# A change to a kernel

A Trainium2 kernel in raw Bass. Each change is traced through the code before it is run; then its result is given, and at the end why.

## The inputs

The reference program's inputs, by name, type and shape:

~~~text
x: float32 [64, 128, 128]
ctx_512: float32 [64, 120, 64]
L0_xattn_Wq: float32 [128, 128]
L0_xattn_Wkv: float32 [256, 64]
L0_xattn_Wo: float32 [128, 128]
L0_ffn_Wr: float32 [8, 128]
L0_ffn_br: float32 [8]
L0_ffn_W1: float32 [8, 512, 128]
L0_ffn_b1: float32 [8, 512]
L0_ffn_W2: float32 [8, 128, 512]
L0_ffn_b2: float32 [8, 128]
L1_xattn_ln1_g: float32 [128]
L1_xattn_ln1_b: float32 [128]
L1_xattn_ln2_g: float32 [128]
L1_xattn_ln2_b: float32 [128]
L1_xattn_a1_wq: float32 [16, 128, 32]
L1_xattn_a1_wk: float32 [16, 128, 32]
L1_xattn_a1_wv: float32 [16, 128, 32]
L1_xattn_a1_li1_w: float32 [512, 128]
L1_xattn_a1_li1_b: float32 [128]
L1_xattn_a1_lnx_g: float32 [128]
L1_xattn_a1_lnx_b: float32 [128]
L1_xattn_a1_lny_g: float32 [128]
L1_xattn_a1_lny_b: float32 [128]
L1_xattn_a1_ln3_g: float32 [128]
L1_xattn_a1_ln3_b: float32 [128]
L1_xattn_a1_li2_w: float32 [128, 512]
L1_xattn_a1_li2_b: float32 [512]
L1_xattn_a1_li3_w: float32 [512, 128]
L1_xattn_a1_li3_b: float32 [128]
L1_xattn_a2_wq: float32 [16, 128, 32]
L1_xattn_a2_wk: float32 [16, 64, 32]
L1_xattn_a2_wv: float32 [16, 64, 32]
L1_xattn_a2_li1_w: float32 [512, 128]
L1_xattn_a2_li1_b: float32 [128]
L1_xattn_a2_lnx_g: float32 [128]
L1_xattn_a2_lnx_b: float32 [128]
L1_xattn_a2_lny_g: float32 [64]
L1_xattn_a2_lny_b: float32 [64]
L1_xattn_a2_ln3_g: float32 [128]
L1_xattn_a2_ln3_b: float32 [128]
L1_xattn_a2_li2_w: float32 [128, 512]
L1_xattn_a2_li2_b: float32 [512]
L1_xattn_a2_li3_w: float32 [512, 128]
L1_xattn_a2_li3_b: float32 [128]
L1_ffn_router_w: float32 [128, 64]
L1_ffn_w1: float32 [64, 128, 128]
L1_ffn_w2: float32 [64, 64, 128]
~~~

## The kernel

This version passes the check below. Parts that the changes do not touch are left out, as marked.

~~~python
import concourse.bass as bass
from concourse import mybir
from contextlib import ExitStack
F32 = mybir.dt.float32
BF16 = mybir.dt.bfloat16
I32 = mybir.dt.int32
U32 = mybir.dt.uint32
ALU = mybir.AluOpType
ACT = mybir.ActivationFunctionType
AX = mybir.AxisListType
P = 128
TOK = 128
CTX = 120
LAT = 64
HEADS = 16
NG = 4
# ... lines 17 to 19 left out
E1, TOPK, CAP, I1 = 64, 4, 128, 64
SCALE = float(D1) ** -0.5
EPS = 1e-5
def positive(n):
    return not isinstance(n, int) or n > 0
class Unit:
    def __init__(self, base, i, per, r):
        self.base, self.i, self.per, self.r = base, i, per, r
    def count(self, each, k=0):
        return self.i * (self.per * each) + ((self.base + self.r) * each + k)
    def shift(self, d):
        return Unit(self.base, self.i, self.per, self.r + d)
def build_program(nc, t, out, NB=64):
    NTOK = NB * TOK
    TILES0 = NB + E0
# ... lines 35 to 37 left out
    CROWS = TOPK * NTOK
    xn0_d = nc.dram_tensor("xn0_d", (NTOK + P, P), F32).ap()
    y0_d = nc.dram_tensor("y0_d", (NTOK, P), F32).ap()
    list0_d = nc.dram_tensor("list0_d", (SLOTS0, 1), I32).ap()
    xn1_d = nc.dram_tensor("xn1_d", (NTOK, P), F32).ap()
    list1_d = nc.dram_tensor("list1_d", (SLOTS1, 2), F32).ap()
    c_d = nc.dram_tensor("c_d", (CROWS, P), F32).ap()
    y127_d = nc.dram_tensor("y127_d", (E1, P), F32).ap()
    ctx = ExitStack()
    with ctx:
        def sb(name, shape, dt=F32):
            return ctx.enter_context(nc.sbuf_tensor(name, shape, dt))
        def sem(name):
            return ctx.enter_context(nc.semaphore(name))
        xres = sb("xres", [P, NB, P])
        ctx_sb = sb("ctx_sb", [CTX, NB, LAT])
        pover = sb("pover", [P, NB, E1])
        big = sb("big", [P, 12288])
# ... lines 56 to 62 left out
        ident = cst[:, 0:128]
# ... lines 64 to 90 left out
        kT = sb("kT", [P, 512])
        kbd = sb("kbd", [P, NG, 512])
        v_all = sb("vS", [P, 1024 + 32])
        vS = v_all[:, 0:1024].rearrange("p (a w) -> p a w", a=2)
        prob = sb("prob", [P, 2, 512])
        pT = sb("pT", [P, 2, 512])
        pTm = sb("pTm", [P, 2, 512])
# ... lines 98 to 100 left out
        oT = sb("oT", [P, 2, 512])
# ... lines 102 to 127 left out
        i8 = sb("i8", [P, 8], U32)
# ... lines 129 to 135 left out
        oh4 = sb("oh4", [P, TOPK, E1])
        oh4s = sb("oh4s", [P, TOPK, E1])
# ... lines 138 to 141 left out
        pos = sb("pos", [P, E1])
        posw = sb("posw", [P, E1])
        over = sb("over", [P, E1])
        dest_f = sb("dest_f", [P, 4])
        dest = sb("dest", [P, 2, 4], U32)
# ... lines 147 to 156 stand in the diff
        silu = pTm[:, 1, :].rearrange("p (b d) -> p b d", d=P)[:, 0:2, :]
        glu = pTm[:, 1, :].rearrange("p (b d) -> p b d", d=P)[:, 2:4, :]
        h0, h0T = prob, pT
        ylast = oT[:, :, :].rearrange("p a (b d) -> p (a b) d", d=P)
        mp = oT[0:1, :, :].rearrange("p a b -> p (a b)")[:, 0:TILES0 * 7].rearrange("p (j e) -> p j e", e=7)
        mp2 = prob[0:1, :, :].rearrange("p a b -> p (a b)")[:, 0:TILES0 * 7].rearrange("p (j e) -> p j e", e=7)
        nt_i = sb("nt_i", [1, E0], I32)
        nt_f = sb("nt_f", [1, E0])
        ends = sb("ends", [1, E0])
        etile, stile, btile = (rS[0:1, at:at + TILES0] for at in (0, P, 2 * P))
        etile_i = sb("etile_i", [1, TILES0], I32)
        base_i = sb("base_i", [1, TILES0], I32)
        kT2 = pTm
        pTb = kbd
# ... lines 171 to 186 stand in the diff
        obank, dbank = bank[4], bank[5]
        m0, m1 = bank[6], bank[7]
        s_const = sem("s_const")
        s_load0 = sem("s_load0")
        s_load = sem("s_load")
# ... lines 192 to 241 left out
        s_ids = [sem(f"s_ids{k}") for k in range(RING)]
        s_idx = sem("s_idx")
# ... lines 244 to 246 left out
        s_htr, s_hT = sem("s_htr"), sem("s_hT")
        s_yps, s_y = sem("s_yps"), sem("s_y")
        s_ysc = [sem(f"s_ysc{k}") for k in range(RING)]
        s_w1 = sem("s_w1")
        s_l1 = sem("s_l1")
        s_sil = sem("s_sil")
# ... lines 253 to 262 stand in the diff
        class Work:
            def __init__(self, i, per, off, first, a, base):
                self.i, self.per, self.off, self.first, self.a, self.base = i, per, off, first, a, base
                self.slot, self.ring = off % 2, off % 4
                self.bs = first % 2
                self.batch = i * 2 + first
                self.T = CTX if a or not base else TOK
                self.rk = LAT if a or not base else P
            def n(self, each, k=0):
                return self.i * (self.per * each) + ((self.base + self.off) * each + k)
# ... lines 273 to 276 left out
            def gb(self, each, k=0):
                return self.i * (2 * each) + ((self.base + self.first) * each + k)
            def pair(self, each):
                return self.i * each + self.first // 2 * each
        NPAIR = NB // 2
        def pipeline_a(eng, half, before_loop=None):
            def fixed(p):
                return lambda d: Work(0, 2, p + d, p + d, 0, 0) if 0 <= p + d < NB else None
# ... lines 285 to 288 left out
        def pipeline_b(eng, half):
# ... lines 290 to 293 left out
            def fixed(p):
                def at(d):
# ... lines 296 to 304 left out
        def ring_rounds(eng, n, step, after):
            for j in range(n):
                step(j // RING, j % RING, j < n - 1)
            after(n // RING - 1)
        def earlier(i, k, d):
            return not isinstance(i, int) or i * RING + k >= d
# ... lines 311 to 314 left out
        def _(sp):
# ... lines 316 to 322 left out
            for dst, name in ((wqT0, "wqT0"), (wkvT0, "wkvT0"), (woT0, "woT0"), (wrT0, "wrT0"),
                              (rw1, "router")):
                sp.dma_start(dst[:, :], t[name]).then_inc(s_load0, 16)
            sp.dma_start(br0[:, :], t["br0"].partition_broadcast(P)).then_inc(s_load0, 16)
            def load_rest():
                sp.dma_start(xres[:, FIRST:NB, :], x_v[:, FIRST:NB, :]).then_inc(s_x[1], 16)
                sp.dma_start(ctx_sb[:, FIRST:NB, :], c_v[:, FIRST:NB, :]).then_inc(s_x[1], 16)
            def load_layer1():
                for a in range(2):
                    for n, dst in (("wq", wq), ("wk", wk), ("wv", wv), ("li1", li1), ("li2", li2),
                                   ("li3", li3), ("b2c", b2c)):
                        rows = LAT if (a == 1 and n in ("wk", "wv")) else P
                        sp.dma_start(dst[a][0:rows, :], t[f"{n}{a}"]).then_inc(s_load, 16)
                    for n, dst in (("li1b", li1b), ("li3b", li3b), ("g_ln", g_ln), ("b_ln", b_ln)):
                        sp.dma_start(dst[a][:, :], t[f"{n}{a}"].partition_broadcast(P)).then_inc(s_load, 16)
                    for k, n in enumerate(("lnxg", "lnxb", "lnyg", "lnyb", "ln3g", "ln3b")):
                        rows = LAT if (a == 1 and n.startswith("lny")) else P
                        sp.dma_start(cols[0:rows, a, k:k + 1], t[f"{n}{a}"]).then_inc(s_load, 16)
            def start_lists():
                sp.wait_ge(s_const, 48)
                sp.wait_ge(s_made, 2)
                rows = SLOTS0 // P
                list0_rows = list0_d.rearrange("(r q) o -> r (q o)", q=P)
                for at in range(0, rows, P):
                    n = min(P, rows - at)
                    sp.dma_start(list0_rows[at:at + n, :], padlist0[0:n, :]).then_inc(s_init, 16)
                list1_v = list1_d.rearrange("(p e) c -> p (e c)", e=E1)
                sp.dma_start(list1_v, padlist1[:, :].bitcast(F32)).then_inc(s_init, 16)
                sp.dma_start(xn0_d[NTOK:NTOK + P, :], zeros[:, :]).then_inc(s_init, 16)
# ... lines 352 to 356 left out
            c_rows = c_d.rearrange("(n p a) d -> n p a d", p=P, a=4)
            zeros4 = zeros[:, :].unsqueeze(1).to_broadcast([P, 4, P])
            n_c = CROWS // (4 * P)
            def store_xn(v, dst):
                sp.wait_ge(s_xn, v.gb(1, 1))
                sp.nop(nofuse=True)
                sp.dma_start(dst[bass.ds(v.batch * P, P), :], xnS[:, v.bs, :])\
                    .then_inc(s_xnd[v.bs], 16)
            def half_a(at):
                if at(0) and isinstance(at(0).i, int) and at(0).off < 4:
                    (start_lists, load_rest, load_layer1, load_experts0)[at(0).off]()
                if at(0):
                    sp.dma_start(c_rows[at(0).batch], zeros4).then_inc(s_c0, 16)
                if at(-3):
                    store_xn(at(-3), xn0_d)
            pipeline_a(sp, half_a)
            for s in range(2):
                sp.wait_ge(s_sc[s], 16 * (NB // 2))
            sp.wait_ge(s_map, 1)
            def tile_ids(i, k, more):
# ... lines 377 to 385 stand in the diff
            sp.wait_ge(s_y, TILES0)
            sp.dma_start(w1_1, t["w1_1"]).then_inc(s_w1, 16)
            sp.dma_start(w2_1, t["w2_1"]).then_inc(s_w1, 16)
            def half_b(at):
                y, t3 = at(4), at(-3)
                if y and y.a == 0:
                    if positive(n := y.b(1, -1)):
                        sp.wait_ge(s_x2, n)
                        sp.nop(nofuse=True)
                    sp.dma_start(yb[:, y.bs, :], y0_d[bass.ds(y.batch * P, P), :])\
                        .then_inc(s_y0[y.bs], 16)
                if t3 and t3.a:
                    store_xn(t3, xn1_d)
            pipeline_b(sp, half_b)
            for s in range(2):
                sp.wait_ge(s_sc1[s], 64 * (NB // 2))
            sp.dma_start(list1[:, 0:E1, :], list1_d.rearrange("(p e) c -> p e c", e=E1))\
                .then_inc(s_l1, 16)
            def store_last(i, k, more):
                sp.wait_ge(s_yl, i * RING + k + 1)
                sp.nop(nofuse=True)
                sp.dma_start(y127_d[bass.ds(i * RING + k, 1), :], ylast[127:128, k, :])\
                    .then_inc(s_yld[k], 16)
# ... lines 409 to 418 stand in the diff
                    sp.nop(nofuse=True)
                sp.dma_start(cb[k].rearrange("p (k d) -> p k d", k=TOPK),
                             c_v4[bass.ds((i * RC + k) * P, P), :, :]).then_inc(s_cld[k], 16)
            def store_out(i, k):
                sp.wait_ge(s_fin, i * RC + k + 1)
                sp.nop(nofuse=True)
                sp.dma_start(out[bass.ds((i * RC + k) * P, P), :], outS[:, k, :])\
                    .then_inc(s_out[k], 16)
            for k in range(RC):
                load_c(0, k)
            for i in range(NB // RC - 1):
                for k in range(RC):
                    store_out(i, k)
                    load_c(i + 1, k)
# ... lines 433 to 439 stand in the diff
        @block.tensor
        def _(pe):
            mm, tr = nc.tensor.matmul, nc.tensor.transpose
            def router_logits(v, b, w, n):
                pe.wait_ge(s_xnT, v.gb(1, 1))
                mm(b[:, 0:n], xnT[:, :], w[:, :], start=True, stop=True).then_inc(s_lgps, 1)
            def router_counts(v, b, n):
                pe.wait_ge(s_mask, v.gb(1, 1))
                mm(b[:, 0:n], ltri[:, :], mask_b[:, 0:n], start=True, stop=True)
                mm(b[:, n:2 * n], onesb[:, :], mask_b[:, 0:n], start=True, stop=True)\
# ... lines 450 to 453 left out
            def score_rows_a(u):
# ... lines 455 to 457 left out
                for k in range(2):
                    if positive(n := u.n(2, k - 1)):
# ... lines 460 to 495 left out
            def half_a(at):
# ... lines 497 to 501 left out
                if h:
# ... lines 503 to 505 left out
                    tr(m0[0:LAT, P:P + CTX], cS[:, :], ident[0:CTX, 0:CTX]).then_inc(s_ht, 1)
                if t3:
                    pe.wait_ge(s_xn, t3.n(1, 1))
                    tr(m0[:, 256:384], xnS[:, t3.bs, :], ident).then_inc(s_xnt, 1)
# ... lines 510 to 523 left out
                if u:
# ... lines 525 to 527 left out
                    tr(obank[:, 0:P], nm, ident).then_inc(s_anmt, 1)
# ... lines 529 to 548 left out
            def tokens_in(u, q):
                k, i = u.r % RING, u.i + u.r // RING
                pe.wait_ge(s_g[k], u.base * 2 + i * 16 + 16)
                if positive(n := u.count(1, -1)):
                    pe.wait_ge(s_gT, n)
                tr(bank[q][:, 0:P], xg[:, k, :], ident).then_inc(s_gt, 1)
# ... lines 555 to 557 left out
            def hidden_t0(u, q):
                pe.wait_ge(s_h, u.count(1, 1))
                if positive(n := u.count(1, -1)):
                    pe.wait_ge(s_hT, n)
# ... lines 562 to 564 left out
            def out0(u, q, e):
                pe.wait_ge(s_hT, u.count(1, 1))
# ... lines 567 to 646 left out
            def half_b(at):
# ... lines 648 to 657 left out
                if t4 and t4.a:
                    pe.wait_ge(s_xn, t4.gb(1, 1))
                    tr(m0[:, 256:384], xnS[:, t4.bs, :], ident).then_inc(s_xnt, 1)
# ... lines 661 to 684 left out
                if u:
                    pe.wait_ge(s_nm, u.l(1, 1))
                    tr(m0[:, 0:P], nm[:, :], ident).then_inc(s_nmt, 1)
# ... lines 688 to 691 left out
                if t2:
# ... lines 693 to 695 left out
                    tr(m0[:, 384:512], z3[:, :], ident).then_inc(s_z3t, 1)
# ... lines 697 to 706 left out
                if t2:
# ... lines 708 to 710 left out
                    for c in range(4):
                        last = mm(m1[:, c * P:(c + 1) * P], li2[t2.a][:, c * P:(c + 1) * P],
                                  z3T[:, :], start=True, stop=True)
                    last.then_inc(s_li2, 1)
                if t:
# ... lines 716 to 718 left out
                    for g in range(4):
                        last = mm(m0[:, 0:P], oT[:, t.slot, g * P:(g + 1) * P],
                                  li1[t.a][:, g * P:(g + 1) * P], start=(g == 0), stop=(g == 3))
                    last.then_inc(s_li1, 1)
                if h:
                    pe.wait_ge(s_k, h.n(1, 1))
                    mm(dbank[0:h.T, :], y[:, :], wv[h.a][0:h.rk, :], start=True, stop=True)\
                        .then_inc(s_vps, 1)
            pipeline_b(pe, half_b)
            pe.wait_ge(s_w1, 32)
            def glu_t(u, q):
                pe.wait_ge(s_h, u.count(1, 1))
# ... lines 731 to 736 stand in the diff
                if positive(n := Unit(0, u.i, RING, u.r).count(1, -1)):
                    pe.wait_ge(s_yl, n)
                mm(bank[6 + q][:, 0:P], h0T[:, q, 0:P],
                   w2_1[:, bass.ds(i * (RING // 2) + k // 2, 1), :].rearrange("p o h -> p (o h)"),
                   start=True, stop=True).then_inc(s_yps, 1)
            def tile1(i, k, more):
                u = Unit(TILES0, i, RING, k)
                q = k % 2
                pe.wait_ge(s_gT, u.count(1, 1))
                pe.wait_ge(s_h, u.count(1, -1))
                mm(bank[2 + q][:, 0:P], xgT[:, q, :],
                   w1_1[:, bass.ds(i * RING + k, 1), :].rearrange("p o f -> p (o f)"),
                   start=True, stop=True).then_inc(s_hps, 1)
# ... lines 750 to 755 stand in the diff
            def end1(last):
                u = Unit(TILES0, last, RING, RING - 1)
                out1(u.shift(-1), 0, last, RING - 2)
                glu_t(u, 1)
# ... lines 760 to 779 stand in the diff
        def _(act):
            af = nc.scalar.activation
            act.wait_ge(s_x[0], 32)
            def half_a(at):
                u, t, t3, h, h2 = at(0), at(-1), at(-3), at(1), at(2)
                if t3:
                    act.wait_ge(s_xnt, t3.n(1, 1))
                if h:
                    act.wait_ge(s_ht, h.n(1, 1))
                    af(cT[:, :], m0[0:LAT, P:P + CTX], ACT.Copy)
                    af(zT[:, :], m0[:, 0:P], ACT.Copy).then_inc(s_zT, 1)
                if t3:
                    af(xnT[:, :], m0[:, 256:384], ACT.Copy).then_inc(s_xnT, 1)
                if h:
                    act.wait_ge(s_qps, h.n(1, 1))
                    af(qT[:, h.slot, 0:P], m1[:, 0:P], ACT.Copy).then_inc(s_q, 1)
                if u:
                    act.wait_ge(s_anmt, u.n(1, 1))
                    af(nmT, obank[:, 0:P], ACT.Copy).then_inc(s_anmT, 1)
# ... lines 799 to 803 left out
                if u:
                    act.wait_ge(s_acols, u.n(1, 1))
                    for k in range(2):
                        dst = pTmb[k][0:CTX, :, :] if u.slot else pTb[0:CTX, 2 * k:2 * k + 2, :]
                        af(dst, core[0:CTX, 2 * k:2 * k + 2, :], ACT.Exp).then_inc(s_aexp, 1)
# ... lines 809 to 816 left out
                if h2:
# ... lines 818 to 820 left out
                    af(cS[:, :], ctx_sb[:, h2.batch, :], ACT.Copy).then_inc(s_c, 1)
            pipeline_a(act, half_a, before_loop=lambda: act.wait_ge(s_x[1], 32))
            def relu(u, q):
# ... lines 824 to 826 left out
                af(h0T[:, q, :], bank[4 + q][:, :], ACT.Relu).then_inc(s_hT, 1)
# ... lines 828 to 840 left out
            def half_b(at):
# ... lines 842 to 846 left out
                if t4 and t4.a:
                    af(xnT[:, :], m0[:, 256:384], ACT.Copy).then_inc(s_xnT, 1)
                if u:
                    act.wait_ge(s_nmt, u.l(1, 1))
                    af(nmT[:, :], m0[:, 0:P], ACT.Copy).then_inc(s_nmT, 1)
                if h:
                    act.wait_ge(s_kps, h.l(1, 1))
                    af(kT2[:, h.slot, 0:4 * h.T], dbank[:, 0:4 * h.T], ACT.Copy).then_inc(s_k, 1)
# ... lines 855 to 866 left out
                if h:
                    act.wait_ge(s_qps, h.n(1, 1))
                    af(qT[:, h.slot, :], obank[:, :], ACT.Copy).then_inc(s_q, 1)
                if t5 and t5.a:
                    act.wait_ge(s_v8, t5.b(1, 1))
                    af(expl[:, :], lg[:, :], ACT.Exp, bias=nv0[:, :], accum_out=esum[:, :])
                    af(e4[:, :], v8[:, 0:TOPK], ACT.Exp, bias=nv0[:, :]).then_inc(s_el, 1)
                if h:
# ... lines 875 to 877 left out
                    af(vS[0:h.T, h.slot, :], dbank[0:h.T, :], ACT.Copy).then_inc(s_v, 1)
                if t2:
                    act.wait_ge(s_li2, t2.l(1, 1))
                    for c in range(4):
                        last = af(hT[:, c * P:(c + 1) * P], m1[:, c * P:(c + 1) * P], ACT.Gelu,
# ... lines 883 to 885 left out
            def silu_part(u, q):
                act.wait_ge(s_hps, u.count(1, 1))
                act.wait_ge(s_h, u.count(1, -1))
                af(silu[:, q, 0:I1], bank[2 + q][:, 0:I1], ACT.Silu).then_inc(s_sil, 1)
            def last_slot(u, k, q):
                act.wait_ge(s_y, u.count(1, 1))
                af(ylast[96:128, k, :], bank[6 + q][96:128, 0:P], ACT.Copy).then_inc(s_yl, 1)
            def tile1(i, k, more):
                u = Unit(TILES0, i, RING, k)
                silu_part(u, k % 2)
                if earlier(i, k, 2):
                    if positive(n := slot_uses(i, k, 2) * 16):
                        act.wait_ge(s_yld[(k - 2) % RING], n)
                    last_slot(u.shift(-2), (k - 2) % RING, k % 2)
            def end1(last):
                for k in (RING - 2, RING - 1):
# ... lines 902 to 920 stand in the diff
            def rstd(st, added, n, rows=P, a=1.0, c=EPS):
                g_.tensor_scalar(st[0:rows, 8:9], st[0:rows, 7:8], a, c, ALU.mult, ALU.add).then_inc(added, 1)
                pool.wait_ge(added, n)
                pool.nop(nofuse=True)
                return g_.tensor_tensor(st[0:rows, 9:10], st[0:rows, 8:9], neghalf[0:rows, :], ALU.pow)
            def normalise(dst, src, st, rows=P):
                return g_.tensor_scalar(dst, src, st[0:rows, 6:7], st[0:rows, 9:10],
                                        ALU.subtract, ALU.mult)
            pool.wait_ge(s_const, 48)
            def half_a(at):
                t2, t5, h2 = at(-2), at(-5), at(2)
                if h2:
                    pool.wait_ge(s_hvar, h2.n(1, 1))
                    pool.nop(nofuse=True)
                    rstd(st_h, s_hadd, h2.n(1, 1)).then_inc(s_hrstd, 1)
                if t5:
# ... lines 937 to 939 left out
                    pool.nop(nofuse=True)
                    g_.indirect_dma_start(out=list0_d, out_offset=bass.IndirectOffsetOnAxis(
                        ap=dest[:, t5.bs, 0:1], axis=0), in_=tokid[:, t5.bs:t5.bs + 1],
                        in_offset=None).then_inc(s_sc[t5.bs], 16)
                if t2:
                    pool.wait_ge(s_nvar, t2.n(1, 1))
# ... lines 946 to 983 stand in the diff
                if k == 0 and positive(n := u.l(1, 0)):
                    pool.wait_ge(s_val, n)
                    pool.nop(nofuse=True)
                g_.affine_select(out=pTmb[k][:, :, :].rearrange("p g (c s) -> p (g c) s", c=4),
                                 in_=pTb[:, 2 * k:2 * k + 2, :].rearrange("p g (c s) -> p (g c) s", c=4),
                                 compare_op=ALU.is_gt, fill=0.0, base=0, pattern=[[0, 8], [-1, P]],
                                 channel_multiplier=1).then_inc(s_pmask, 1)
            def scatter_pick(v, k):
                if v and v.a:
                    pool.wait_ge(s_dest, v.gb(1, 1))
                    pool.nop(nofuse=True)
                    g_.indirect_dma_start(out=list1_d, out_offset=bass.IndirectOffsetOnAxis(
                        ap=dest[:, v.bs, k:k + 1], axis=0), in_=pay[:, v.bs, k, :],
                        in_offset=None, bounds_check=SLOTS1 - 1, oob_is_err=False)\
                        .then_inc(s_sc1[v.bs], 16)
            def half_b(at):
                u, t, t2, t3, t6, t7, t8, h2 = (at(0), at(-1), at(-2), at(-3), at(-6), at(-7),
                                                at(-8), at(2))
                if t2:
                    g_.tensor_tensor(ssa[:, :], xxb[:, t2.ring, :], xo[:, :], ALU.add).then_inc(s_ssa, 1)
                    pool.wait_ge(s_ssa, t2.l(1, 1))
                    pool.nop(nofuse=True)
                    if t2.a:
                        g_.tensor_tensor(ssb[:, :], ssa[:, :], xres[:, t2.batch, :], ALU.add).then_inc(s_ssb, 1)
# ... lines 1008 to 1036 left out
                if h2:
                    pool.wait_ge(s_xvar, h2.l(1, 1))
                    pool.nop(nofuse=True)
                    rstd(st_x, s_xadd, h2.l(1, 1)).then_inc(s_xrstd, 1)
                    pool.wait_ge(s_xrstd, h2.l(1, 1))
                    if positive(n := h2.n(1, 0)):
                        pool.wait_ge(s_ht, n)
                        pool.nop(nofuse=True)
                    normalise(zS[:, :], xx[:, :], st_x).then_inc(s_z, 1)
                    if positive(n := h2.l(1, -3)):
                        pool.wait_ge(s_xo, n)
                        pool.nop(nofuse=True)
                    g_.tensor_tensor(xxb[:, h2.ring, :], xx[:, :], li1b[h2.a][:, :], ALU.add)\
                        .then_inc(s_xxb, 1)
                if t:
                    pool.wait_ge(s_3var, t.l(1, 1))
                    pool.nop(nofuse=True)
                    rstd(st_3, s_3add, t.l(1, 1)).then_inc(s_3rstd, 1)
            pipeline_b(pool, half_b)
# ... lines 1056 to 1068 stand in the diff
                    pool.nop(nofuse=True)
                g_.tensor_tensor(csum2[:, k % 2, 0:256], cb[k][:, 0:256], cb[k][:, 256:512],
                                 ALU.add).then_inc(s_cs, 1)
            for j in range(NB):
                step_c(j // RC, j % RC)
        @block.vector
        def _(dve):
            v_ = nc.vector
            def after():
                dve.drain()
            def copy(o, i):
                return v_.tensor_copy(o, i)
            def norm_stats(st, src, done, rows=P):
                v_.bn_stats(st[0:rows, 0:6], src)
                after()
                v_.bn_aggr(st[0:rows, 6:8], st[0:rows, 0:6]).then_inc(done, 1)
            def normalise(dst, src, st, rows=P):
                return v_.tensor_scalar(dst, src, st[0:rows, 6:7], st[0:rows, 9:10],
# ... lines 1087 to 1094 left out
            copy(ltri[:, :], xx[:, :]).then_inc(s_made, 1)
# ... lines 1096 to 1113 left out
            def dest_a(v):
# ... lines 1115 to 1129 left out
                copy(dest[:, s, 0:1], dest_f[:, 0:1]).then_inc(s_dest, 1)
# ... lines 1131 to 1148 left out
            def half_a(at):
# ... lines 1150 to 1179 left out
                if t3:
# ... lines 1181 to 1183 left out
                    v_.tensor_tensor(lg[:, 0:E0], dbank[:, 0:E0], br0[:, :], ALU.add).then_inc(s_lg, 1)
# ... lines 1185 to 1209 left out
            copy(etile_i[:, :], etile[:, :]).then_inc(s_map, 1)
# ... lines 1211 to 1217 left out
            def tokens_T(u, q):
# ... lines 1219 to 1221 left out
                copy(xgT[:, q, :], bank[q][:, 0:P]).then_inc(s_gT, 1)
# ... lines 1223 to 1234 left out
            def tile0(i, k, more):
                u = Unit(0, i, RING, k)
                hidden0(u, k % 2, expert(i, k))
                if earlier(i, k, 2):
                    if positive(n := slot_uses(i, k, 2) * 16):
                        dve.wait_ge(s_ysc[(k - 2) % RING], n)
# ... lines 1241 to 1244 left out
            def end0(last):
                for k in (RING - 2, RING - 1):
                    dve.wait_ge(s_ysc[k], last * 16)
# ... lines 1248 to 1269 left out
            def second_norm(h):
                src = xp[:, h.bs, :] if h.a else xres[:, h.batch, :]
# ... lines 1272 to 1290 left out
            def choose(v):
# ... lines 1292 to 1305 left out
                copy(mask_b[:, :], mask_f[:, :]).then_inc(s_mask, 1)
            def positions(v):
                dve.wait_ge(s_cum, v.gb(1, 1))
                v_.tensor_tensor(pos[:, :], m1[:, 256:256 + E1], count1[:, :], ALU.add)
                after()
                v_.tensor_tensor(count1[:, :], m1[:, 256 + E1:256 + 2 * E1], count1[:, :], ALU.add)\
                    .then_inc(s_cumr, 1)
                v_.scalar_tensor_tensor(posw[:, :], pos[:, :], float(E1), iota64, ALU.mult, ALU.add)
                v_.scalar_tensor_tensor(over[:, :], pos[:, :], float(CAP), mask_f[:, :],
                                        ALU.is_ge, ALU.mult).then_inc(s_pos, 1)
            def destinations(v):
                s = v.bs
                if positive(n := v.pair(64)):
                    dve.wait_ge(s_sc1[v.bs], n)
                dve.wait_ge(s_pos, v.b(1, 1))
                dve.wait_ge(s_el, v.b(1, 1))
                v_.reciprocal(rsum[:, :], esum[:, :])
                v_.tensor_tensor(oh4s[:, :, :], oh4[:, :, :],
                                 posw[:, :].unsqueeze(1).to_broadcast([P, TOPK, E1]), ALU.mult)
                after()
# ... lines 1326 to 1332 stand in the diff
            def row_maxima(u):
                T = u.T
                dve.wait_ge(s_score, u.l(1, 1))
                v_.tensor_reduce(nm[:, :].rearrange("p (g k) -> p g k", g=NG)[:, :, 0:4],
                                 core[:, :, 0:4 * T].rearrange("p g (c t) -> p g c t", c=4),
                                 AX.X, ALU.max, negate=True).then_inc(s_nm, 1)
            def half_b(at):
                u, t, t2, t3, t4, t5, t6 = (at(0), at(-1), at(-2), at(-3), at(-4), at(-5), at(-6))
                h2 = at(2)
# ... lines 1342 to 1348 left out
                if t:
# ... lines 1350 to 1352 left out
                    v_.tensor_tensor(oT[:, t.slot, :], obank[:, :], rS[:, :], ALU.mult)\
# ... lines 1354 to 1358 left out
                if t3:
                    dve.wait_ge(s_ss, t3.l(1, 1))
                    dve.wait_ge(s_li3, t3.l(1, 1))
                    dst = xres[:, t3.batch, :] if t3.a else xp[:, t3.bs, :]
                    v_.tensor_tensor(dst, m1[:, 0:P], ss[:, t3.slot, :], ALU.add).then_inc(s_sum, 1)
                if t4 and t4.a:
                    dve.wait_ge(s_lgps, t4.gb(1, 1))
                    copy(lg[:, :], m1[:, 128:192]).then_inc(s_lg, 1)
# ... lines 1367 to 1384 left out
                if t:
                    dve.wait_ge(s_li1, t.n(1, 1))
                    dve.wait_ge(s_xxb, t.l(1, 1))
                    if positive(n := t.l(1, 0)):
                        dve.wait_ge(s_ss, n)
                    v_.tensor_tensor(xo[:, :], m0[:, 0:P], xxb[:, t.ring, :], ALU.add)\
                        .then_inc(s_xo, 1)
                    after()
                    norm_stats(st_3, xo[:, :], s_3var)
                if t3 and t3.a:
                    dve.wait_ge(s_nrstd, t3.gb(1, 1))
                    dve.wait_ge(s_xnd[t3.bs], t3.pair(16) + 16 * (NB // 2))
# ... lines 1397 to 1410 stand in the diff
                v_.tensor_tensor(glu[:, q, q * I1:(q + 1) * I1], bank[2 + q][:, I1:2 * I1], silu[:, q, 0:I1],
                                 ALU.mult).then_inc(s_h, 1)
            def gate_T(u, q):
# ... lines 1414 to 1426 stand in the diff
                gate(u, k % 2)
                if earlier(i, k, 2):
                    result1(i, k, 2)
                if earlier(i, k, 1):
# ... lines 1431 to 1445 stand in the diff
                u = Unit(0, i, RC, k)
                q = k % 2
                dve.wait_ge(s_ov, u.count(1, 1))
                v_.tensor_tensor(acc[:, k, :],
                                 xres[:, bass.ds(i * RC + k, 1), :].rearrange("p o d -> p (o d)"),
                                 bank[2 + q][:, 0:P], ALU.add).then_inc(s_acc, 1)
                dve.wait_ge(s_cs, u.count(1, 1))
# ... lines 1453 to 1459 stand in the diff
                step_c(j // RC, j % RC)
CST_WIDTH = 238 + 80 + 512 + 128
CSTI_WIDTH = 256 + 2 + 8
def constants(np, NB):
    ntok = NB * TOK
# ... lines 1465 to 1469 left out
    c[:, 224:232] = np.arange(E0) * ntok
# ... lines 1471 to 1475 left out
    for g in range(4):
        c[:, 830 + 40 * g:838 + 40 * g] = 1.0
    n = np.zeros((P, CSTI_WIDTH), np.int32)
    n[:, 0:128] = ntok + np.arange(P)
    n[:, 128:256:2] = (TOPK * ntok + p)[:, None]
# ... lines 1481 to 1487 stand in the diff
    o = {"x": a["x"], "ctx": a["ctx_512"]}
    NB = a["x"].shape[0]
    o["cst"], o["cst_i"] = constants(np, NB)
    o["ltri"] = np.triu(np.ones((P, P), np.float32), 1)
# ... lines 1492 to 1520 left out
def kernel(**inputs):
# ... lines 1522 to 1526 left out
    NB = a["x"].shape[0]
# ... lines 1528 to 1534 left out
~~~

## The check

Each version is built for the chip and then run in the instruction-level simulator with its race detector on. The run must end, and the outputs must be finite and agree with the reference within bounds. A version can fail by a data race, a semaphore race, a deadlock, NaN or inf, wrong values, a read of memory that it has not written, or a refusal by the build. The simulator fills memory that was never written with NaN and refuses most reads of bytes that still belong to an earlier tile.

## Change 1, to the kernel above

~~~diff
--- before.py
+++ after.py
@@ -147,10 +147,8 @@
         pay = sb("pay", [P, 2, TOPK, 2])
         pay_i = pay[:, :, :, :].bitcast(I32)
         RING = 8
-        RC = 4
-        ids = sb("ids", [P, RING], I32)
-        idr = sb("idr", [P, RING], I32)
-        wcol = sb("wcol", [P, RING])
+        RC = 8
+        ids = sb("ids", [P, TILES0], I32)
         xg = qT[:, :, :].rearrange("p a (b d) -> p (a b) d", d=P)
         yS = vS[:, :, :].rearrange("p a (b d) -> p (a b) d", d=P)
         xgT = pTm[:, 0, :].rearrange("p (b d) -> p b d", d=P)[:, 0:2, :]
@@ -171,16 +169,14 @@
         pTmb = (prob, pT)
         nm = rdx[:, 0:P]
         nmT = rdx[:, P:2 * P]
-        list1 = kbd[:, 0, 0:2 * (E1 + 4)].rearrange("p (e c) -> p e c", c=2)
+        list1 = kbd[:, 0, 0:2 * E1].rearrange("p (e c) -> p e c", c=2)
         list1_i = list1.bitcast(I32)
-        y127 = kbd[0:E1, 1, 0:P]
-        cb = [vS[:, 0, :], vS[:, 1, :], oT[:, 0, :], oT[:, 1, :]]
-        poS = pT[:, 0, :].rearrange("p (b d) -> p b d", d=P)
-        poT = pT[:, 1, :].rearrange("p (b d) -> p b d", d=P)
+        ids1 = kbd[:, 2, 0:E1].bitcast(I32)
+        y127 = kbd[:, 1, 0:P]
+        cb = [big[:, 512 * k:512 * k + 512] for k in range(RC)]
         csum2 = prob
-        acc = pTm[:, 0, :].rearrange("p (b d) -> p b d", d=P)
-        acc2 = pTm[:, 1, :].rearrange("p (b d) -> p b d", d=P)
-        outS = kT[:, :].rearrange("p (b d) -> p b d", d=P)
+        acc, acc2, outS = (big[:, 512 * RC + P * RC * k:512 * RC + P * RC * (k + 1)]
+                           .rearrange("p (b d) -> p b d", d=P) for k in range(3))
         core = ctx.enter_context(nc.psum_tensor("core", [P, 4, 512], F32))
         bank = [core[:, i, :] for i in range(4)]
         bank += [ctx.enter_context(nc.psum_tensor(f"bank{i}", [P, 512], F32)) for i in range(4, 8)]
@@ -253,10 +249,10 @@
         s_yl = sem("s_yl")
         s_y127d = sem("s_y127d")
         s_yld = [sem(f"s_yld{k}") for k in range(RING)]
-        s_cld = [sem(f"s_cld{k}") for k in range(RC)]
-        s_po, s_pot, s_poT = sem("s_po"), sem("s_pot"), sem("s_poT")
+        s_cld, CLD = s_ids, 16 * (TILES0 // RING)
+        s_pot, s_poT = sem("s_pot"), sem("s_poT")
         s_ov, s_acc, s_cs, s_fin = sem("s_ov"), sem("s_acc"), sem("s_cs"), sem("s_fin")
-        s_out = [sem(f"s_out{k}") for k in range(RC)]
+        s_out, OUT = s_yld, 16 * (E1 // RING)
         N_LOADS = 2 * 17
         FIRST = min(8, NB // 2)
         NINIT = -(-(SLOTS0 // P) // P) + 2
@@ -377,9 +373,10 @@
                 at = sp.value_load(base_i[0:1, bass.ds(i * RING + k, 1)], min_val=0,
                                    max_val=SLOTS0 - P)
                 if positive(n := i * 16):
-                    sp.wait_ge(s_ysc[k], n)
+                    sp.wait_ge(s_ids[k], n)
                     sp.nop(nofuse=True)
-                sp.dma_start(ids[:, k:k + 1], list0_d[bass.ds(at, P), :]).then_inc(s_ids[k], 16)
+                j = i * RING + k
+                sp.dma_start(ids[:, j:j + 1], list0_d[bass.ds(at, P), :]).then_inc(s_ids[k], 16)
             ring_rounds(sp, TILES0, tile_ids, lambda last: None)
             for k in range(RING):
                 sp.wait_ge(s_ysc[k], 16 * (TILES0 // RING))
@@ -409,10 +406,11 @@
             ring_rounds(sp, E1, store_last, lambda last: None)
             for k in range(RING):
                 sp.wait_ge(s_yld[k], 16 * (E1 // RING))
-            sp.dma_start(y127[:, :], y127_d).then_inc(s_y127d, 16)
+            for q in range(2):
+                sp.dma_start(y127[E1 * q:E1 * q + E1, :], y127_d).then_inc(s_y127d, 16)
             for k in range(RING):
                 sp.wait_ge(s_ysc[k], 16 * ((TILES0 + E1) // RING))
-            c_v4 = c_d.rearrange("(k t) d -> t k d", k=TOPK)
+            c_v4 = c_d.rearrange("(t k) d -> t k d", k=TOPK)
             def load_c(i, k):
                 if positive(n := (i * RC + k) - RC + 1):
                     sp.wait_ge(s_cs, n)
@@ -433,7 +431,7 @@
             for k in range(RC):
                 store_out(NB // RC - 1, k)
             for k in range(RC):
-                sp.wait_ge(s_out[k], 16 * (NB // RC))
+                sp.wait_ge(s_out[k], OUT + 16 * (NB // RC))
             sp.wait_ge(s_c0, 16 * n_c)
             for s in range(2):
                 sp.wait_ge(s_xnd[s], 16 * NB)
@@ -731,6 +729,12 @@
                 pe.wait_ge(s_hT, u.count(1, -1))
                 pe.nop(nofuse=True)
                 tr(bank[4 + q][:, 0:P], glu[:, q, :], ident).then_inc(s_htr, 1)
+            def over_t(u, j):
+                pe.wait_ge(s_hT, u.count(1, -1))
+                if positive(j):
+                    pe.wait_ge(s_poT, j)
+                tr(bank[4][:, P:2 * P], pover[:, 2 * j:2 * j + 2, :].rearrange("p b e -> p (b e)"), ident)\
+                    .then_inc(s_pot, 1)
             def out1(u, q, i, k):
                 pe.wait_ge(s_hT, u.count(1, 1))
                 pe.wait_ge(s_y, u.count(1, -1))
@@ -750,6 +754,8 @@
                 if earlier(i, k, 2):
                     out1(u.shift(-2), q, i, k - 2)
                 if earlier(i, k, 1):
+                    if q == 1:
+                        over_t(u.shift(-1), i * (RING // 2) + k // 2)
                     glu_t(u.shift(-1), 1 - q)
                 if more:
                     tokens_in(u.shift(1), 1 - q)
@@ -760,20 +766,15 @@
                 out1(u, 1, last, RING - 1)
             tokens_in(Unit(TILES0, 0, RING, 0), 0)
             ring_rounds(pe, E1, tile1, end1)
-            pe.wait_ge(s_y127d, 16)
+            pe.wait_ge(s_y127d, 32)
             def step_c(i, k):
                 u = Unit(0, i, RC, k)
-                q = k % 2
-                pe.wait_ge(s_po, u.count(1, 1))
-                if positive(n := u.count(1, -1)):
-                    pe.wait_ge(s_poT, n)
-                    pe.nop(nofuse=True)
-                tr(bank[q][0:E1, 0:P], poS[:, k, 0:E1], ident).then_inc(s_pot, 1)
-                pe.wait_ge(s_poT, u.count(1, 1))
+                q, b = k % 2, i * RC + k
                 if positive(n := u.count(1, -1)):
                     pe.wait_ge(s_acc, n)
-                mm(bank[2 + q][:, 0:P], poT[0:E1, k, :], y127[:, :], start=True, stop=True)\
-                    .then_inc(s_ov, 1)
+                rows = slice(E1 * q, E1 * q + E1)
+                mm(bank[2 + q][:, 0:P], pover[rows, b - q:b - q + 2, :].rearrange("p b e -> p (b e)"),
+                   y127[rows, :], start=True, stop=True).then_inc(s_ov, 1)
             for j in range(NB):
                 step_c(j // RC, j % RC)
         @block.scalar
@@ -902,19 +903,6 @@
                     act.wait_ge(s_yld[k], last * 16)
                     last_slot(Unit(TILES0, last, RING, k), k, k % 2)
             ring_rounds(act, E1, tile1, end1)
-            def step_c(i, k):
-                u = Unit(0, i, RC, k)
-                if positive(n := u.count(1, -3)):
-                    act.wait_ge(s_pot, n)
-                    act.nop(nofuse=True)
-                af(poS[:, k, 0:E1], pover[:, bass.ds(i * RC + k, 1), :].rearrange("p o e -> p (o e)"),
-                   ACT.Copy).then_inc(s_po, 1)
-                act.wait_ge(s_pot, u.count(1, 1))
-                if positive(n := u.count(1, -3)):
-                    act.wait_ge(s_ov, n)
-                af(poT[0:E1, k, :], bank[k % 2][0:E1, 0:P], ACT.Copy).then_inc(s_poT, 1)
-            for j in range(NB):
-                step_c(j // RC, j % RC)
         @block.gpsimd
         def _(pool):
             g_ = nc.gpsimd
@@ -946,38 +934,34 @@
                     pool.nop(nofuse=True)
                     rstd(st_n, s_nadd, t2.n(1, 1)).then_inc(s_nrstd, 1)
             pipeline_a(pool, half_a)
-            def gather(u, k, src, ready):
-                ready(u, k)
+            def gather(u, k, src, at):
                 if positive(n := u.count(1, 1 - RING)):
                     pool.wait_ge(s_gt, n)
                     pool.nop(nofuse=True)
                 g_.indirect_dma_start(out=xg[:, k, :], out_offset=None, in_=src,
-                                      in_offset=bass.IndirectOffsetOnAxis(
-                                          ap=ids[:, k:k + 1].bitcast(U32), axis=0))\
+                                      in_offset=bass.IndirectOffsetOnAxis(ap=at.bitcast(U32), axis=0))\
                     .then_inc(s_g[k], 16)
-            def scatter(u, k, dst, idx):
+            def scatter(u, k, dst, at):
                 pool.wait_ge(s_y, u.count(1, 1))
                 pool.nop(nofuse=True)
                 g_.indirect_dma_start(out=dst, out_offset=bass.IndirectOffsetOnAxis(
-                    ap=idx[:, k:k + 1].bitcast(U32), axis=0), in_=yS[:, k, :], in_offset=None,
+                    ap=at.bitcast(U32), axis=0), in_=yS[:, k, :], in_offset=None,
                     bounds_check=dst.shape[0] - 1, oob_is_err=False)\
                     .then_inc(s_ysc[k], 16)
-            def experts(n, base, src, dst, idx, ready):
-                LAG = 4
-                def step(i, k, more):
-                    u = Unit(base, i, RING, k)
-                    gather(u, k, src, ready)
-                    if earlier(i, k, LAG):
-                        scatter(u.shift(-LAG), (k - LAG) % RING, dst, idx)
-                def after(last):
-                    for k in range(RING - LAG, RING):
-                        scatter(Unit(base, last, RING, k), k, dst, idx)
-                ring_rounds(pool, n, step, after)
+            def experts(n, base, lag, src, dst, from_rows, to_rows, ready):
+                for j in range(n + lag):
+                    if j < n:
+                        ready(j)
+                        gather(Unit(base, 0, RING, j), j % RING, src, from_rows(j))
+                    if j >= lag:
+                        scatter(Unit(base, 0, RING, j - lag), (j - lag) % RING, dst, to_rows(j - lag))
             for s in range(2):
                 pool.wait_ge(s_xnd[s], 16 * (NB // 2))
             pool.wait_ge(s_c0, 16 * (CROWS // (4 * P)))
-            experts(TILES0, 0, xn0_d, y0_d, ids,
-                    lambda u, k: pool.wait_ge(s_ids[k], u.i * 16 + 16))
+            def ids_there(j):
+                pool.wait_ge(s_ids[j % RING], j // RING * 16 + 16)
+            tile_rows = lambda j: ids[:, j:j + 1]
+            experts(TILES0, 0, 4, xn0_d, y0_d, tile_rows, tile_rows, ids_there)
             def mask_pair(u, k):
                 pool.wait_ge(s_pexp, u.l(2, k + 1))
                 pool.nop(nofuse=True)
@@ -1056,13 +1040,15 @@
             for s in range(2):
                 pool.wait_ge(s_xnd[s], 16 * NB)
             pool.wait_ge(s_c0, 16 * (CROWS // (4 * P)))
-            def indices_there(u, k):
-                pool.wait_ge(s_idx, Unit(0, u.i, RING, u.r).count(1, 1))
-                pool.nop(nofuse=True)
-            experts(E1, TILES0, xn1_d, c_d, idr, indices_there)
+            def indices_there(j):
+                if j == 0:
+                    pool.wait_ge(s_idx, 1)
+                    pool.nop(nofuse=True)
+            experts(E1, TILES0, 5, xn1_d, c_d, lambda j: ids1[:, j:j + 1],
+                    lambda j: list1_i[:, j, 0:1], indices_there)
             def step_c(i, k):
                 u = Unit(0, i, RC, k)
-                pool.wait_ge(s_cld[k], u.i * 16 + 16)
+                pool.wait_ge(s_cld[k], CLD + u.i * 16 + 16)
                 pool.nop(nofuse=True)
                 if positive(n := u.count(1, -1)):
                     pool.wait_ge(s_fin, n)
@@ -1326,7 +1312,7 @@
                 v_.scalar_tensor_tensor(pover[:, v.batch, :], expl[:, :], rsum[:, :], over[:, :],
                                         ALU.mult, ALU.mult)
                 v_.tensor_reduce(dest_f[:, :], oh4s[:, :, :], AX.X, ALU.add)
-                v_.tensor_scalar(pay_i[:, s, :, 0], pay_i[:, s, :, 0], 2.0 * P, None, ALU.add)
+                v_.tensor_scalar(pay_i[:, s, :, 0], pay_i[:, s, :, 0], 2.0 * P * TOPK, None, ALU.add)
                 v_.tensor_scalar(pay[:, s, :, 1], e4[:, :], rsum[:, :], None, ALU.mult)
                 after()
                 copy(dest[:, s, :], dest_f[:, :]).then_inc(s_dest, 1)
@@ -1397,14 +1383,8 @@
                     normalise(xnS[:, t3.bs, :], xres[:, t3.batch, :], st_n).then_inc(s_xn, 1)
             pipeline_b(dve, half_b)
             dve.wait_ge(s_l1, 16)
-            v_.memset(list1[:, E1:E1 + 4, :], 0.0)
-            after()
-            def indices(i, k):
-                k, i = k % RING, i + k // RING
-                one = bass.ds(i * RING + k, 1)
-                copy(wcol[:, k:k + 1], list1[:, one, 1])
-                v_.tensor_scalar(ids[:, k:k + 1], list1_i[:, one, 0], NTOK - 1, None,
-                                 ALU.bitwise_and).then_inc(s_idx, 1)
+            v_.tensor_scalar(ids1, list1_i[:, :, 0], 2, NTOK - 1, ALU.logical_shift_right,
+                             ALU.bitwise_and).then_inc(s_idx, 1)
             def gate(u, q):
                 dve.wait_ge(s_sil, Unit(0, u.i, RING, u.r).count(1, 1))
                 dve.wait_ge(s_htr, u.count(1, -1))
@@ -1414,13 +1394,17 @@
                 dve.wait_ge(s_htr, u.count(1, 1))
                 dve.wait_ge(s_yps, u.count(1, -1))
                 copy(h0T[:, q, 0:P], bank[4 + q][:, 0:P]).then_inc(s_hT, 1)
+            def over_T(j):
+                dve.wait_ge(s_pot, j + 1)
+                copy(pover[:, 2 * j:2 * j + 2, :].rearrange("p b e -> p (b e)"), bank[4][:, P:2 * P])\
+                    .then_inc(s_poT, 1)
             def result1(i, k, d):
                 u, k = Unit(TILES0, i, RING, k - d), (k - d) % RING
                 dve.wait_ge(s_yps, u.count(1, 1))
                 dve.wait_ge(s_ysc[k], slot_uses(i, u.r, 0) * 16 + 16 * (TILES0 // RING))
                 dve.nop(nofuse=True)
-                copy(idr[:, k:k + 1], list1_i[:, bass.ds(i * RING + u.r, 1), 0])
-                v_.tensor_scalar(yS[:, k, :], bank[6 + k % 2][:, 0:P], wcol[:, k:k + 1], None,
+                j = i * RING + u.r
+                v_.tensor_scalar(yS[:, k, :], bank[6 + k % 2][:, 0:P], list1[:, j, 1:2], None,
                                  ALU.mult).then_inc(s_y, 1)
             def tile1(i, k, more):
                 u = Unit(TILES0, i, RING, k)
@@ -1431,15 +1415,14 @@
                     gate_T(u.shift(-1), (k - 1) % 2)
                 if more:
                     tokens_T(u.shift(1), 1 - k % 2)
-                indices(i, k + 4)
+                if k % 2 == 1:
+                    over_T(i * (RING // 2) + k // 2)
             def end1(last):
                 result1(last, RING - 1, 1)
                 gate_T(Unit(TILES0, last, RING, RING - 1), 1)
                 result1(last, RING - 1, 0)
             for q in range(2):
                 v_.memset(glu[:, q, (1 - q) * I1:(2 - q) * I1], 0.0)
-            for k in range(4):
-                indices(0, k)
             tokens_T(Unit(TILES0, 0, RING, 0), 0)
             ring_rounds(dve, E1, tile1, end1)
             def step_c(i, k):
@@ -1453,7 +1436,7 @@
                 v_.tensor_tensor(acc2[:, k, :], csum2[:, q, 0:P], csum2[:, q, P:2 * P], ALU.add)
                 after()
                 if positive(n := i * 16):
-                    dve.wait_ge(s_out[k], n)
+                    dve.wait_ge(s_out[k], OUT + n)
                 v_.tensor_tensor(outS[:, k, :], acc[:, k, :], acc2[:, k, :], ALU.add)\
                     .then_inc(s_fin, 1)
             for j in range(NB):
@@ -1481,7 +1464,7 @@
     for s in range(2):
         n[:, 256 + s] = p + TOK * s - 2 * TOK
         for k in range(TOPK):
-            n[:, 258 + 4 * s + k] = k * ntok + p + TOK * s - 2 * TOK
+            n[:, 258 + 4 * s + k] = (p + TOK * s - 2 * TOK) * TOPK + k
     return c, n
 def layouts(np, a):
     c = np.ascontiguousarray
~~~

### Trace

1. Hunks in order.
- RC goes 4 to 8; `ids` becomes [P, TILES0]; `idr` and `wcol` go.
- `list1` shrinks to E1 entries. `ids1` is placed in kbd[:,2,0:64] and `y127` covers all partitions of kbd[:,1,0:128]. `cb`, `acc`, `acc2` and `outS` move into `big`. `poS` and `poT` go.
- `s_cld` becomes `s_ids` with offset CLD, `s_out` becomes `s_yld` with offset OUT, and `s_po` goes.
- SP: `tile_ids` waits on `s_ids[k]`, `y127` is loaded twice, `c_v4` is token-major, and the final wait gains OUT.
- PE: `over_t` is added to tile1 (bank 4, columns 128:256), and step_c reads `pover`.
- ACT: step_c is removed.
- Pool: gather and scatter take column APs, `experts` is unrolled, and layer 1 has lag 5.
- DVE: `pay_i` steps by 2·P·TOPK, there is one `ids1` op, `over_T` is added, and weights are read from `list1`.
- Host: payload starts at token*4+k.

2. Sizes. E0 is 8 (columns 224:232), so TILES0 = 72 at NB = 64. In `big`, `cb` takes 0:4096, and the three [P,8,128] buffers take 1024 each up to 7168, within 12288. `ids` grows by 192 bytes net per partition after `idr` and `wcol` go. The full total cannot be formed from the printed lines, but the growth is small.

3. Does `tile_ids` lose protection by waiting on `s_ids[k] >= i*16` instead of `s_ysc`? Tile j = i*8+k writes its own column, so nothing is overwritten. The wait makes the earlier DMA on that semaphore complete before the next is issued. Pool's `ids_there(j)` wants j//8*16+16: 16 for j=0, 80 for j=36, 144 for j=71. Each value is reached only by the full increment of its own DMA.

4. Shared semaphores. `s_ids[k]` ends layer 0 at 16*9 = 144 = CLD. The first `load_c` follows SP's `s_ysc` waits at 16*17, after Pool's last `s_ids` wait. Pool then wants 160 and on to 272, and each reload waits for `s_cs`, which follows Pool's `s_cld` wait. `s_yld[k]` reaches 8*16 = 128 = OUT, and SP waits for it before any `store_out`. DVE wants 128+16i, and the final wait is 256. Only one DMA at a time is in flight on either.

5. Is `big` still being read when `cb` is loaded? The placement of `w1_1` and `w2_1` is left out; assume they fill `big`. `load_c` follows every scatter completion; those follow `s_y`, `s_yps` and the last matmuls, and PE completes in program order. DVE's first `acc` write follows `s_ov`, later still in PE order. Slot reuse: `load_c(1,0)` wants s_cs >= 1. DVE rewrites `outS` only after s_out[0] >= 144. With the drain in each DVE step_c, these orders cover all four buffers.

6. Pool unrolled. `Unit(base,0,8,j).count(1,1-RING)` is base+j-7, the count after tile j-8's transpose. Layer 1: j=0 wants s_gt >= 65, j=30 wants 95, j=63 wants 128. PE wants `s_g[k]` at 144+16(i+1), unchanged.

7. Can lag 5 deadlock? Gather m+1 sits behind scatter m-5, which needs y(m-5). DVE makes y(m-2) in tile1(m), and y(m-5) in tile1(m-3), needing tokens only up to m-3. DVE's y(m) needs scatter m-8, issued after gather m-3. That gather needs only transpose m-11. The tail j=64..68 issues scatters 59..63. No cycle forms.

8. Index content. `pay_i` starts at (p+128s-256)*4+k and adds 1024 before each use. The first use of slot s gives (p+128s)*4+k and the second adds 256 tokens, all exact in fp32. `ids1` is (v>>2)&(NTOK-1), the token; both ops are bit-vector ones and the shift is below 32. Padding is 4*ntok+p, which gathers row p/4, a written row, and scatters to v > CROWS-1, which `bounds_check` drops. `(t k)` matches v = 4t+k, so `c_v4` yields each token's four rows.

9. Who writes `ids1` and `list1` before use? DVE waits `s_l1` 16 and writes `ids1` once; `indices_there(0)` waits s_idx >= 1. The three kbd areas are 0:128 of row 0, 0:128 of row 1 and 0:64 of row 2, so they are disjoint. Old `pTb` users are behind the last `s_sc1` scatters through the pipeline. result1's j for i=1, k=0, d=2 is 8-2 = 6, the right column. The dropped memset covered only entries E1..E1+3, no longer read.

10. Bank 4 sharing. At odd tile m, PE runs `over_t(u.shift(-1), j)` with j=(m-1)/2, then `glu_t(m-1)` into bank 4 columns 0:128. Does DVE still read bank 4? The wait is s_hT >= 72+m-2, meaning tile m-3's copy from bank 4 is done. `s_poT >= j` means `over_T(j-1)` is done. At m=1: s_hT >= 71 and no `s_poT` wait, so could an `obank` reader from half_b remain? PE has already waited s_gT for tile 1, made by DVE after gate(0), which waited on ACT's silu(0). Both engines are therefore past half_b, and `pover` is fully written.

11. Next trips. `over_T(j)` may read bank 4 while PE runs tile m+1, which writes bank 5 for glu, bank 6 for output, and banks 0..3. Bank 4 is next written at m+2, behind s_poT >= j+1. For m=31, j=15; for m=63, j=31 and end1 writes bank 5. `over_t` precedes `glu_t` and tokens_in on PE; DVE's `over_T` comes after gate_T and tokens_T, whose inputs PE issues without waiting for this `over_T`. No circular wait.

12. Does in-place transposition of `pover` give the right operand? Pair j is [128 tokens, 2*64]; after transpose, row 64b+e, column token. step_c for batch b uses rows 64q..64q+63 of pair (b-q)/2, a [64,128] stationary operand, and `y127` on those same rows, duplicated by the two DMAs. Both operands start at partition 0 or 64, legal row positions. Loops cover j = 0..31, exactly 32 pairs at NB=64.

13. Is `over_T(31)` finished before step_c? PE waits s_y127d 32, both DMAs. SP issued them after all `s_yld`, hence after ACT's `last_slot(63)`, which waited for y(63); DVE issues that in end1 after `over_T(31)`. The same chain frees banks 2 and 3. Later batches wait s_acc >= b-1, so b=2 overwrites bank 2 after acc(0).

14. Removed ACT step: its waits on `s_ov` and `s_pot` vanish with `poS` and `poT`; no remaining printed wait names `s_po`. The final counts of `s_pot` and `s_poT` are 32, and their last waits are for 32 and 31. Whether PE's missing `nop` after the two waits in `over_t` matters: tokens_in has the same form, but the Trainium skill does not state a builder rule for it.

15. Weighing: no printed line yields a fault. The riskiest new access is the in-place rewrite of `pover` through bank 4, closed by `dve.wait_ge(s_pot, j + 1)` and `pe.wait_ge(s_poT, j)`, with `pe.wait_ge(s_y127d, 32)` for the final reads. Residual risk lies in the layout of `big` and the space total, both left out. The forecast is that it passes.

Verdict before the run: it passes the check (chance of passing: 83 in 100).

### Result

The version passed the check. It also gave the right result on a Trainium2 chip.

## Why change 1 passed

A near version failed with a data race:

~~~text
PsumBankConflict: PSUM bank conflict (core 0): DVE READ(bank4) and the earlier PE WRITE(bank4) both use PSUM bank 4, partitions 0-31, and nothing orders them: the earlier instruction is PE instruction #17878 and engine DVE is only synchronized with PE instructions through #17877.
Prior Instruction I-29238 :  PE Matmult out=[dt.float32@bank4_set+128:[[512, 128], [1, 128]]] in=[dt.float32@cst_set:[[958, 128], [1, 128]], dt.float32@pover_set:[[4096, 128], [1, 128]]] start_tensor_calc=True stop_tensor_calc=True is_transpose=True tile_size=(128, 128) tile_position=(0, 0)  update:S[s_pot]++1
[cut]
~~~

From that version to this one:

~~~diff
--- before.py
+++ after.py
@@ -730,5 +730,6 @@
                 pe.nop(nofuse=True)
                 tr(bank[4 + q][:, 0:P], glu[:, q, :], ident).then_inc(s_htr, 1)
-            def over_t(j):
+            def over_t(u, j):
+                pe.wait_ge(s_hT, u.count(1, -1))
                 if positive(j):
                     pe.wait_ge(s_poT, j)
@@ -754,9 +755,7 @@
                     out1(u.shift(-2), q, i, k - 2)
                 if earlier(i, k, 1):
-                    if q == 1 and positive(j := i * (RING // 2) + k // 2):
-                        pe.wait_ge(s_poT, j)
+                    if q == 1:
+                        over_t(u.shift(-1), i * (RING // 2) + k // 2)
                     glu_t(u.shift(-1), 1 - q)
-                if q == 1:
-                    over_t(i * (RING // 2) + k // 2)
                 if more:
                     tokens_in(u.shift(1), 1 - q)
~~~

The tightest place is bank 4, where PE writes both the `glu` transpose (columns 0:128) and the `pover` transpose (columns 128:256). DVE reads the first in `gate_T` and the second in `over_T`.

In the near version `over_t` stood after `glu_t`. `gate_T` waits for `s_htr`, which `glu_t` raises, and for `s_yps` of an earlier tile, so DVE could read bank 4 while the next PE instruction wrote it. The message says this: the prior instruction I-29238 writes `bank4_set+128` and updates `s_pot`, it is PE #17878, and DVE is synchronized only through #17877, likely the `glu` transpose. The columns differ, but the PSUM page's rule is bank and quadrant, not address.

This version issues `over_t` first. Matmuls complete in program order (TensorE page), so `dve.wait_ge(s_htr, u.count(1, 1))` covers both writes. `over_T` stands after `gate_T` in `tile1`, so it too reads after both.

Moved ahead of `glu_t`, `over_t` has its own `pe.wait_ge(s_hT, u.count(1, -1))`: at tile m that is 72+m-2, the copy of tile m-3, the last bank 4 reader of the `glu` part. `pe.wait_ge(s_poT, j)` holds the write back until the previous `over_T` has read the bank. Omitting either wait in the new order was not run.

The trace in hindsight. The forecast was right. Steps 10 and 11 decided it. They close the PE writes against earlier readers, but use the order "over_t precedes glu_t on PE" only against a circular wait. That this order lets `s_htr` cover the `pover` transpose before `gate_T` reads bank 4 is never said.

Step 11 is false in "and banks 0..3": for even tile m+1 the printed writes there are bank 2 (`bank[2 + q]`) and bank 1 (`tokens_in` with `1 - q`); the conclusion stands.

Step 5 rested on a guess about what fills `big`; step 2 left the space total open. The pass settles that the build finds room, and that the missing `nop` in step 14 is accepted.

To carry over. When a PE write is added to a PSUM bank and quadrant that another engine already reads, check that before each read that engine has waited, there or at an earlier instruction, for a semaphore raised at or after the last PE write to that bank and quadrant (by a PE matmul, transpose or drain, or behind a wait for one, not by a bare trailing `nop`) that is not itself held back until after the read, even if the columns are disjoint, and that the write itself stands behind waits for the earlier readers.
